# A change to a kernel

A Trainium2 kernel in raw Bass. Each change is traced through the code before it is run; then its result is given, and at the end why.

## The inputs

From the reference program:

~~~python
kernel_name = 'mk_macaron_d2_jaxref_r8_f95d7f'
~~~

The reference program's inputs, by name, type and shape:

~~~text
L0_attn_x: float32 [32, 256, 128]
L0_attn_Wq: float32 [128, 128]
L0_attn_bq: float32 [128]
L0_attn_Wd: float32 [128, 32]
L0_attn_bd: float32 [32]
L0_attn_Wu: float32 [32, 256]
L0_attn_bu: float32 [256]
L0_attn_Wo: float32 [128, 128]
L0_attn_bo: float32 [128]
L0_ffn_weight: float32 [128, 128]
L0_ffn_aux_weight1: float32 [128, 128]
L0_ffn_aux_weight2: float32 [128, 128]
L0_ffn_bias: float32 [128]
L1_attn_Q: float32 [64, 128, 16]
L1_attn_K: float32 [64, 128, 16]
L1_attn_V: float32 [64, 128, 16]
L1_attn_W: float32 [128, 64, 16]
L1_ffn_w_freq_real: float32 [128, 128]
L1_ffn_w_freq_imag: float32 [128, 128]
L1_ffn_bias: float32 [128]
~~~

## The kernel

This version passes the check below. Parts that the changes do not touch are left out, as marked.

~~~python
import concourse.bass as bass
import numpy as np
from concourse import mybir
from contextlib import ExitStack
F32 = mybir.dt.float32
F32R = mybir.dt.float32r
BF16 = mybir.dt.bfloat16
ALU = mybir.AluOpType
ACT = mybir.ActivationFunctionType
AX = mybir.AxisListType
B, T, D = 32, 256, 128
P = 128
TILES = B * T // P
BT = T // P
# ... lines 15 to 20 left out
H, DQ, DV = 16, 64, 64
PAIRS = H // 2
# ... lines 23 to 39 left out
def count(n):
    return n.i * n.step + n.base if isinstance(n, Count) else n
# ... lines 42 to 46 left out
    last = (G - LEAD) // 2
    before = []
# ... lines 49 to 61 left out
        before = stages
# ... lines 63 to 76 left out
def build(nc, x, Wq, bq, Wd, bd, Wu, bu, Wo, bo, W1, W2, W3, ffn_bias, Q, K, V, W, w_re, w_im, fft_bias, dft, out):
    ctx = ExitStack()
    with ctx:
        def sb(name, shape, dt=F32):
            return ctx.enter_context(nc.sbuf_tensor(name, shape, dt))
        def sem(name):
            return ctx.enter_context(nc.semaphore(name))
        x_all = sb("x_all", [P, TILES * D])
        ident = sb("ident", [P, P])
        mask = sb("mask", [P, T])
# ... lines 87 to 94 left out
        space = sb("space", [P, 2 * BT * H * DV + 2 * PAIRS * T])
        q_raw, k_raw, v_raw = (space[0:DQ, k * D * H:(k + 1) * D * H] for k in range(3))
# ... lines 97 to 99 left out
        w23 = sb("w23", [P, D]); wc = sb("wc", [P, D])
        wkv_hi = sb("wkv_hi", [P, 2 * D], F32R); wkv_lo = sb("wkv_lo", [P, 2 * D], F32R)
        wq_hi = sb("wq_hi", [P, D], F32R); wq_lo = sb("wq_lo", [P, D], F32R); bq_col = sb("bq_col", [P, 1])
        abT = sb("abT", [P, 2, D]); circ = sb("circ", [P, D])
        bias_bf = sb("bias_bf", [P, 5 * D], BF16)
        kvrow = sb("kvrow", [1, 2 * D])
        rest = sb("rest", [1, 2, 3 * D])
        wqk_hi = sb("wqk_hi", [P, 2, H * DQ], F32R); wqk_lo = sb("wqk_lo", [P, 2, H * DQ], F32R)
        v_hi = sb("v_hi", [P, H * DV], F32R); v_lo = sb("v_lo", [P, H * DV], F32R)
        wz = sb("wz", [P, PAIRS, D])
        half_neg = sb("half_neg", [P, GT]); eps_t = sb("eps_t", [P, GT])
        bst = sb("bst", [P, 2, GT, 6]); mv = sb("mv", [P, 2, GT, 2])
        veps = sb("veps", [P, 2, GT]); rstd = sb("rstd", [P, 2, GT]); minus_1 = sb("minus_1", [P, GT])
        neg_mean = sb("neg_mean", [P, 2, GT]); shift = sb("shift", [P, 2, GT])
        act_pause = sb("act_pause", [P, 2])
        pause = sb("pause", [P, 7])
        z_bst = sb("z_bst", [P, BT, 6]); z_mv = sb("z_mv", [P, BT, 2]); z_veps = sb("z_veps", [P, BT])
        z_rstd = sb("z_rstd", [P, BT]); z_xn = sb("z_xn", [P, BT * D]); z_xT = sb("z_xT", [P, T])
        xn = sb("xn", [P, 2, GW])
        xT = sb("xT", [P, 2, GW])
        th = sb("th", [P, 2, GW])
        xl_hi = sb("xl_hi", [P, 2, GW], F32R); xl_lo = sb("xl_lo", [P, 2, GW], F32R)
        eq = sb("eq", [P, GW]); rq = sb("rq", [P, GW]); ek = sb("ek", [P, GT, P])
        phq = sb("phq", [P, 2, GW]); phk = sb("phk", [P, GT, P])
        vones = sb("vones", [P, GT, P + 1])
        cbd = sb("cbd", [P, GB, P + H0])
# ... lines 126 to 133 stand in the diff
        vv = space[:, 0:2 * BT * H * DV].rearrange("p (r t n) -> p r t n", r=2, t=BT)
        y_ring = space[:, 2 * BT * H * DV:]
        yT = y_ring.rearrange("p (r a t) -> p r a t", r=2, a=PAIRS)
        ps = ctx.enter_context(nc.psum_tensor("ps", [P, 8, 512], F32))
        in_x = [sem(f"in_x{k}") for k in range(3)]; in_ffn = sem("in_ffn")
        in_small = sem("in_small"); in_bias = sem("in_bias"); in_qk = sem("in_qk"); in_vw = sem("in_vw")
        pool_const = sem("pool_const");
        su_pe = sem("su_pe"); su_ev = sem("su_ev"); su_row = sem("su_row"); bias_ready = sem("bias_ready")
        su_hi = sem("su_hi"); su_lo = sem("su_lo"); w_heads_ready = sem("w_heads_ready")
        stats_done = sem("stats_done"); mv_ready = sem("mv_ready")
        pool_step = sem("pool_step"); rstd_ready = sem("rstd_ready")
        shift_ready = sem("shift_ready"); neg_mean_ready = sem("neg_mean_ready")
        xn_ready = sem("xn_ready"); xn_act_ready = sem("xn_act_ready"); tr_done = sem("tr_done"); xT_ready = sem("xT_ready"); xllo_ready = sem("xllo_ready"); wlin_ready = sem("wlin_ready")
        mm_done = sem("mm_done"); th_ready = sem("th_ready"); x_ready = sem("x_ready")
# ... lines 148 to 154 stand in the diff
        pv_done = sem("pv_done"); y_ready = sem("y_ready")
        v_done = sem("v_done"); v_ready = sem("v_ready"); w_done = sem("w_done")
        xhi_ready = sem("xhi_ready"); xlo_ready = sem("xlo_ready")
        z_stats_done = sem("z_stats_done"); z_mv_ready = sem("z_mv_ready"); z_veps_ready = sem("z_veps_ready")
        z_rstd_ready = sem("z_rstd_ready"); z_xn_ready = sem("z_xn_ready"); z_tr_done = sem("z_tr_done")
        z_xT_ready = sem("z_xT_ready"); out_ready = sem("out_ready"); out_done = sem("out_done")
        block = ctx.enter_context(nc.Block())
        FFN_LOADS, SMALL_LOADS, BIAS_LOADS = 3, 9, 4
        X_LOADS = (0, 2, 5, G)
        def xg(g, t=0, n=GT):
            return x_all[:, bass.ds(count(g * GW + t * D), n * D)]
        def xb(b, t=0, n=BT):
            return x_all[:, bass.ds(count(b * (BT * D) + t * D), n * D)]
        LIN_Q, LIN_KV, LIN_C, LIN_N, LIN_O = 1, 2, 4, 5, 7
        kv = ps[:, LIN_KV:LIN_KV + 2, :].rearrange("p b (t n) -> p (b t) n", n=2 * P)
        num_den = ps[:, LIN_N:LIN_N + 2, :].rearrange("p b (t n) -> p (b t) n", n=2 * P)
        BANK_OUT = 5
        def y_turned(g):
            return LIN_O if isinstance(g, int) and g == G - 1 else 0
        V_BANKS, W_BANKS = (4, 7), (0, 6)
        BANK_QK, BANK_S, BANK_X, BANK_T, BANK_Y = 0, 1, 5, 6, 7
        FIRST_V_BANKS = (BANK_X, BANK_T)
        FFN1, LIN, FFN2, SPEC1 = range(4)
        SOFT = 4 * G
        ACT_TILES = {FFN1: 2, LIN: 3, FFN2: 2, SPEC1: 2}
        X_TURN, LN_TURN, W_TURN, V_TURN, Z_TURN = 2, 4, 3, 6, 6
# ... lines 181 to 185 left out
        def _(sp):
            def tiles_of(a, b0, b1):
                return a[b0:b1].rearrange("b (t p) d -> p (b t) d", p=P)
            for k, w in enumerate((W1, W2, W3)):
# ... lines 190 to 207 left out
        def _(pool):
# ... lines 209 to 219 left out
            nc.gpsimd.affine_select(out=mask[:], in_=mask[:], compare_op=ALU.is_ge, fill=MASKED, base=P,
                                    pattern=[[-1, T]], channel_multiplier=1).then_inc(pool_const, 1)
# ... lines 222 to 276 left out
        def _(dve):
# ... lines 278 to 284 left out
            def split(cur, at, n):
                for part in range(3):
                    piece = bias_bf[32 * part:32 * part + 1, at:at + n]
                    rowstep(nc.vector.tensor_copy(piece, cur))
                    if part < 2:
                        nxt = rest[:, part, 0:n]
                        rowstep(nc.vector.tensor_copy(nxt, piece))
                        rowstep(nc.vector.tensor_tensor(nxt, cur, nxt, ALU.subtract))
# ... lines 293 to 298 left out
            def bias_of_keys_values():
                dve.wait_ge(su_ev, 5)
                nc.vector.tensor_tensor(wkv_lo[:], ps[:, 4, 0:2 * D], wkv_hi[:].bitcast(F32), ALU.subtract)
                nc.vector.tensor_tensor(wq_lo[:], wq_s[:], wq_hi[:].bitcast(F32), ALU.subtract).then_inc(wlin_ready, 1)
# ... lines 303 to 322 left out
            def normalise(n, xs, w, j):
# ... lines 324 to 326 left out
                for t in range(w):
                    last = nc.vector.tensor_scalar(xn[:, j, t * D:(t + 1) * D], xs(t), mv[:, j, t, 0:1],
                                                   rstd[:, j, t:t + 1], ALU.subtract, ALU.mult)
# ... lines 330 to 361 left out
            def x_lin_low(g, j):
# ... lines 363 to 366 left out
                nc.vector.tensor_tensor(xl_lo[:, j, :], ps[:, 0, :], xl_hi[:, j, :].bitcast(F32), ALU.subtract).then_inc(xllo_ready, 1)
# ... lines 368 to 374 left out
                                        c[:, :, P:P + 1].to_broadcast([P, GB, H0]), ALU.mult).then_inc(cbd_ready, 1)
            def z_and_y(g, j):
                dve.wait_ge(nd_done, count(g + 1))
                nc.vector.tensor_scalar(den[:], num_den[:, :, P:P + H0], Z_EPS, None, ALU.add).then_inc(den_ready, 1)
                dve.wait_ge(den_ready, count(g + 1))
                nc.vector.reciprocal(zr[:], den[:]).then_inc(zr_ready, 1)
                dve.wait_ge(zr_ready, count(g + 1))
                if above_0(g):
                    dve.wait_ge(y0t_done, count(g))
                nc.vector.tensor_tensor(y0[:].rearrange("p t (h e) -> p t h e", e=E0),
                                        num_den[:, :, 0:P].rearrange("p t (h e) -> p t h e", e=E0),
                                        zr[:].unsqueeze(3).to_broadcast([P, GT, H0, E0]), ALU.mult).then_inc(y0_ready, 1)
            phases(dve, [[(3, g_norm(FFN1)), (5, g_stats(FFN1)), (0, add_tanh(0))],
                         [(1, context_mask), (1, phi_q), (4, g_norm(LIN)), (5, g_stats(LIN)), (3, x_lin_low), (2, phi_k), (1, z_and_y),
                          (0, add_bank(mm_done, G, lambda j: LIN_O))],
                         [(3, g_norm(FFN2)), (5, g_stats(FFN2)), (0, add_tanh(1))],
                         [(3, g_norm(SPEC1)), (5, g_stats(SPEC1)), (0, add_bank(mm_done, 3 * G, lambda j: BANK_OUT + j))]],
                   early={-2: bias_parts, 1: bias_of_keys_values})
            def ln_soft_stats(b, j):
                stats(b + SOFT, lambda t: xb(b, t, 1), BT, j, 4 * G)
            def ln_soft_norm(b, j):
                normalise(b + SOFT, lambda t: xb(b, t, 1), BT, j)
            def x_low(b, j):
                dve.wait_ge(xhi_ready, count(b + 1))
                nc.vector.tensor_tensor(x_lo[:, j, :], ps[:, BANK_X, 0:T], x_hi[:, j, :].bitcast(F32), ALU.subtract).then_inc(xlo_ready, 1)
            def qk_low(n, j):
# ... lines 401 to 408 stand in the diff
                for h in range(2):
                    dve.wait_ge(s_done, count(2 * n + (1 + h)))
                    nc.vector.memset(pause[:, 2 * j + h:2 * j + h + 1], 0.0)
                    for qt in range(2):
                        w = (qt + 1) * P
                        o = ps[:, BANK_S + 2 * j + h, qt * P:qt * P + w]
                        last = nc.vector.tensor_tensor_reduce(o, o, mask[:, T - w:T], -1.0, -MASKED, ALU.add, ALU.min,
                                                              neg_max[:, j, 2 * h + qt:2 * h + qt + 1])
                    last.then_inc(max_ready, 1)
            def inv_sum(n, j):
                dve.wait_ge(exp_ready, count(2 * n + 2))
                if above_0(n - 1):
                    dve.wait_ge(pn_ready, count(n - 1))
                nc.vector.reciprocal(rinv[:, j, :], rsum[:, j, :]).then_inc(rinv_ready, 1)
            def probs_T(n, j):
                dve.wait_ge(pt_done, count(n + 1))
                if above_0(n - 1):
                    dve.wait_ge(pv_done, count(n - 1))
                nc.vector.tensor_copy(pT[:, j].rearrange("p h b q -> p (h b q)")[:, 0:512],
                                      ps[:, BANK_T, :]).then_inc(pTa_ready, 1)
            def add_z(b, w_after=None):
                dve.wait_ge(w_done, count(b + 1 if w_after is None else w_after))
                nc.vector.tensor_tensor(xb(b), ps[:, BANK_X, 0:BT * D], xb(b), ALU.add).then_inc(x_ready, 1)
            def add_spectral(b, w_after):
                dve.wait_ge(w_done, count(w_after))
                nc.vector.tensor_tensor(xb(b), ps[:, BANK_X, BT * D:], xb(b), ALU.add).then_inc(out_ready, 1)
# ... lines 435 to 445 left out
            def z_norm(b):
                dve.wait_ge(z_rstd_ready, count(b + 1))
                if above_0(b):
                    dve.wait_ge(z_tr_done, count(b))
                for t in range(BT):
                    last = nc.vector.tensor_scalar(z_xn[:, t * D:(t + 1) * D], xb(b, t, 1), z_mv[:, t, 0:1],
                                                   z_rstd[:, t:t + 1], ALU.subtract, ALU.mult)
                last.then_inc(z_xn_ready, 1)
            def qk_weights_low():
                for i in range(4):
                    dve.wait_ge(su_hi, count(i + 1))
                    at = slice(512 * (i % 2), 512 * (i % 2) + 512)
                    nc.vector.scalar_tensor_tensor(out=wqk_lo[:, i // 2, at], in0=ps[:, i, :], scalar=QK_SCALES[i // 2],
                                                   in1=wqk_hi[:, i // 2, at].bitcast(F32),
                                                   op0=ALU.mult, op1=ALU.subtract).then_inc(su_lo, 1)
            def v_low():
                for i in range(2):
                    dve.wait_ge(su_hi, count(4 + i + 1))
                    nc.vector.tensor_tensor(v_lo[:, 512 * i:512 * i + 512], ps[:, V_BANKS[i], :],
                                            v_hi[:, 512 * i:512 * i + 512].bitcast(F32), ALU.subtract).then_inc(su_lo, 1)
            ln_soft_stats(0, 0)
            ln_soft_norm(0, 0)
            ln_soft_stats(1, 1)
            qk_weights_low()
            x_low(0, 0)
            v_low()
            ln_soft_norm(1, 1)
            qk_low(0, 0)
            qk_low(1, 1)
            mask_scores(0, 0)
            mask_scores(1, 1)
            def batch(b, jb, first=False, last=False):
                for p in range(0, PAIRS, 2):
                    n = b * PAIRS + p
                    inv_sum(n, 0)
                    if p == 0 and above_0(b - 1):
                        z_norm(b - 2)
                    if p == LN_TURN and has_batch(b + 2):
                        ln_soft_stats(b + 2, jb)
                    if p == Z_TURN and not first:
                        z_stats(b - 1)
                    if p == X_TURN and not last:
                        x_low(b + 1, 1 - jb)
                    if not (first and p == 0):
                        probs_T(n - 1, 1)
                    if not (last and p == PAIRS - 2):
                        qk_low(n + 2, 0)
                    if p + 1 == LN_TURN + 3 and has_batch(b + 2):
                        ln_soft_norm(b + 2, jb)
                    if not (last and p == PAIRS - 2):
                        qk_low(n + 3, 1)
                    if p + 1 == W_TURN + 2 and not first:
                        add_z(b - 1)
                        if above_0(b - 1):
                            add_spectral(b - 2, b)
                    probs_T(n, 0)
                    inv_sum(n + 1, 1)
                    if not (last and p == PAIRS - 2):
                        mask_scores(n + 2, 0)
                        mask_scores(n + 3, 1)
            batches(dve, batch)
            z_norm(B - 2)
            probs_T(B * PAIRS - 1, 1)
            add_spectral(B - 2, B)
            add_z(B - 1, B + 1)
            z_stats(B - 1)
            z_norm(B - 1)
            add_spectral(B - 1, B + 2)
        @block.scalar
        def _(act):
            for done, dst, src in ((in_bias, rows[:, FFN_B:FFN_B + D], ffn_bias.unsqueeze(0)), (in_small, bq_col[:], bq.unsqueeze(1)),
                                   (in_bias, rows[:, FFT_B:FFT_B + D], fft_bias.unsqueeze(0)),
                                   (in_bias, rows[:, BO_B:BO_B + D], bo.unsqueeze(0)), (in_bias, rows[:, KV_B:KV_B + 2 * D], bu.unsqueeze(0))):
                act.dma_start(dst, src).then_inc(done, 16)
            act.wait_ge(su_pe, 1)
            nc.scalar.copy(wt_s[:, 0:2, :].rearrange("p a d -> p (a d)"), ps[:, 0, 0:2 * D]).then_inc(su_ev, 1)
            act.wait_ge(su_pe, 2)
            nc.scalar.copy(w23[:], ps[:, 2, 0:D]).then_inc(su_ev, 1)
            act.wait_ge(su_pe, 3)
            nc.scalar.copy(wc[:], ps[:, 3, 0:D]).then_inc(su_ev, 1)
            def small_out():
                act.wait_ge(su_pe, 4)
                nc.scalar.copy(wt_s[0:R, 2, :], ps[0:R, 2, 0:D])
                nc.scalar.copy(abT[:, 0, :], ps[:, 3, 0:D])
                nc.scalar.mul(abT[:, 1, :], ps[:, 3, D:2 * D], -1.0).then_inc(su_ev, 1)
                act.wait_ge(su_pe, 5)
                nc.scalar.copy(wkv_hi[:], ps[:, 4, 0:2 * D])
                nc.scalar.copy(wq_hi[:], wq_s[:])
# ... lines 534 to 538 left out
            def v_high():
                for i in range(2):
                    act.wait_ge(su_pe, count(10 + i))
                    nc.scalar.copy(v_hi[:, 512 * i:512 * i + 512], ps[:, V_BANKS[i], :]).then_inc(su_hi, 1)
# ... lines 543 to 546 left out
            def act_norm(phase):
                def f(g, j):
# ... lines 549 to 552 left out
                    nc.scalar.copy(act_pause[:, j:j + 1], shift[:, j, 0:1])
# ... lines 554 to 558 left out
            def xT_out(phase):
                def f(g, j):
# ... lines 561 to 567 left out
                    if phase == LIN:
                        nc.scalar.copy(xl_hi[:, j, :], ps[:, 0, :]).then_inc(xT_ready, 1)
                    else:
                        nc.scalar.copy(xT[:, j, :], ps[:, j, :]).then_inc(xT_ready, 1)
# ... lines 572 to 583 left out
                nc.scalar.activation(ek[:], kv[:, :, 0:P], ACT.Exp, bias=-1.0).then_inc(ek_ready, 1)
            def values_lin(g, j):
                if above_0(g):
                    act.wait_ge(ctx_done, count(g))
                nc.scalar.copy(vones[:, :, 0:P], kv[:, :, P:2 * P]).then_inc(v0_ready, 1)
            def exp_q(g, j):
                act.wait_ge(q_done, count(g + 1))
                if above_0(g):
                    act.wait_ge(phq_ready, count(g))
                nc.scalar.activation(eq[:], ps[:, LIN_Q, :], ACT.Exp, bias=bq_col[:])
                nc.scalar.activation(rq[:], ps[:, LIN_Q, :], ACT.Relu, bias=bq_col[:]).then_inc(eq_ready, 1)
            def y0T_out(g, j):
                act.wait_ge(y0t_done, count(g + 1))
                act.wait_ge(mm_done, count(g + G))
                nc.scalar.copy(yT0[:], ps[:, y_turned(g), :]).then_inc(yT0_ready, 1)
            phases(act, [[(2, xT_out(FFN1)), (3, act_norm(FFN1)), (1, tanh(FFN1, 0))],
                         [(0, y0T_out), (4, act_norm(LIN)), (2, exp_k), (3, xT_out(LIN)), (2, values_lin), (2, exp_q)],
                         [(2, xT_out(FFN2)), (3, act_norm(FFN2)), (1, tanh(FFN2, 1))],
                         [(2, xT_out(SPEC1)), (3, act_norm(SPEC1))]],
                   early={0: small_out})
            def x_high(b, j):
                act.wait_ge(tr_done, count(b + (SOFT + 1)))
                if above_0(2 * PAIRS * (b - 1)):
                    act.wait_ge(s_done, count(2 * PAIRS * (b - 1)))
                nc.scalar.copy(x_hi[:, j, :], ps[:, BANK_X, 0:T]).then_inc(xhi_ready, 1)
            def qk_whole(n):
# ... lines 610 to 626 stand in the diff
                    kept = n - 1 if buf == 0 else n - 3
                    if above_0(kept):
                        act.wait_ge(pt_done, count(kept))
                    if above_0(n - 1):
                        act.wait_ge(rinv_ready, count(n - 1))
                for qt in range(2):
                    w = (qt + 1) * P
                    at = 2 * h + qt
                    dst = pr[:, buf, h, 0, :] if qt == 0 else pr[:, buf, h, 1:3, :].rearrange("p b k -> p (b k)")
                    last = nc.scalar.activation(dst, ps[:, BANK_S + 2 * j + h, qt * P:qt * P + w], ACT.Exp,
                                                bias=neg_max[:, j, at:at + 1], scale=-1.0, accum_out=rsum[:, j, at:at + 1])
                last.then_inc(exp_ready, 1)
            def probs_T(n, j):
                act.wait_ge(pt_done, count(n + 1))
                if above_0(n - 1):
                    act.wait_ge(pv_done, count(n - 1))
                nc.scalar.copy(pT[:, j].rearrange("p h b q -> p (h b q)")[:, 512:768], ps[:, BANK_Y, j * T:(j + 1) * T]).then_inc(pTb_ready, 1)
            def values_out(b, j, c, bank=BANK_X):
                act.wait_ge(v_done, count(4 * b + (c + 1)))
                if c == 0:
                    if above_0(PAIRS * (b - 1)):
                        act.wait_ge(pv_done, count(PAIRS * (b - 1)))
                nc.scalar.copy(vv[:, j, c % 2, 512 * (c // 2):512 * (c // 2) + 512], ps[:, bank, :]).then_inc(v_ready, 1)
            def y_out(b, jb, p, first=False):
                act.wait_ge(pv_done, count(b * PAIRS + p))
                if p == 1 and above_0(b - 1):
                    act.wait_ge(w_done, count(b - 1))
                at = jb * PAIRS + p - 1
                if at > 0:
                    nc.scalar.copy(y_ring[:, (at - 1) * T:(at + 1) * T], ps[:, BANK_Y, :]).then_inc(y_ready, 1)
                else:
                    if not first:
                        nc.scalar.copy(yT[:, 1, PAIRS - 1, :], ps[:, BANK_Y, 0:T])
                    nc.scalar.copy(yT[:, 0, 0, :], ps[:, BANK_Y, T:2 * T]).then_inc(y_ready, 1)
            def last_y_out():
                act.wait_ge(pv_done, B * PAIRS)
                nc.scalar.copy(yT[:, 1, PAIRS - 1, :], ps[:, BANK_Y, 0:T]).then_inc(y_ready, 1)
            def z_xT_out(b, w_after=None):
                act.wait_ge(z_tr_done, count(b + 1))
                if above_0(b):
                    act.wait_ge(w_done, count(b + 1 if w_after is None else w_after))
                nc.scalar.copy(z_xT[:], ps[:, BANK_X, T:2 * T]).then_inc(z_xT_ready, 1)
            qk_weights_high()
            x_high(0, 0)
            v_high()
            w_out()
            qk_whole(0)
            qk_high_even(0, 1)
# ... lines 675 to 680 stand in the diff
                for p in range(0, PAIRS, 2):
                    n = b * PAIRS + p
                    if p > 0:
                        y_out(b, jb, p - 1, first)
                    elif not first:
                        y_out(b - 1, 1 - jb, PAIRS - 1)
                    if not (last and p == PAIRS - 2):
                        qk_whole(n + 2)
                    if p == 0:
                        values_out(b, jb, 2)
                    if p == X_TURN and above_0(b - 1):
                        z_xT_out(b - 2)
                    if p == X_TURN and not last:
                        x_high(b + 1, 1 - jb)
                    if p == V_TURN and not last:
                        values_out(b + 1, 1 - jb, 0)
                    if not (last and p == PAIRS - 2):
                        qk_high_even(n + 2, b * (PAIRS // 2) + (p // 2 + 2))
                    exp_head(n + 1, 1, 0, pr_of(p + 1))
                    if not (first and p == 0):
# ... lines 701 to 706 stand in the diff
                    if p == V_TURN and not last:
                        values_out(b + 1, 1 - jb, 1)
                    probs_T(n, 0)
                    if not (last and p == PAIRS - 2):
                        exp_head(n + 2, 0, 0, 0)
                        exp_head(n + 2, 0, 1, 0)
            batches(act, batch)
            y_out(B - 1, 1, PAIRS - 1)
            z_xT_out(B - 2)
            probs_T(B * PAIRS - 1, 1)
            last_y_out()
            z_xT_out(B - 1, B + 1)
        @block.tensor
        def _(pe):
            mm, tr = nc.tensor.matmul, nc.tensor.transpose
            wu_kv = wu_s[:].rearrange("r (h s e) -> r s h e", s=2, e=E0)
            pe.wait_ge(pool_const, 3)
            pe.wait_ge(in_ffn, 16 * FFN_LOADS)
            tr(ps[:, 0, 0:D], w123_s[:, 0, :], ident[:])
            tr(ps[:, 0, D:2 * D], w123_s[:, 1, :], ident[:]).then_inc(su_pe, 1)
            pe.wait_ge(su_ev, 1)
            mm(ps[:, 2, 0:D], wt_s[:, 1, :], w123_s[:, 2, :], start=True, stop=True).then_inc(su_pe, 1)
            pe.wait_ge(su_ev, 2)
            mm(ps[:, 3, 0:D], wt_s[:, 0, :], w23[:], start=True, stop=True).then_inc(su_pe, 1)
            pe.wait_ge(su_ev, 3)
            def small_products():
# ... lines 733 to 735 left out
                mm(ps[:, 3, 0:D], wre_s[:], cos, start=True, stop=False, skip_group_check=True)
                mm(ps[:, 3, 0:D], wim_s[:], sin, start=False, stop=True, skip_group_check=True)
                mm(ps[:, 3, D:2 * D], wim_s[:], cos, start=True, stop=False, skip_group_check=True)
                mm(ps[:, 3, D:2 * D], wre_s[:], nsin, start=False, stop=True, skip_group_check=True).then_inc(su_pe, 1)
                pe.wait_ge(su_ev, 4)
                for s in range(2):
                    mm(ps[:, 4, s * D:(s + 1) * D], wt_s[0:R, 2, :], wu_kv[:, s], start=True, stop=True)
                for s in range(2):
                    mm(ps[0:1, 7, s * D:(s + 1) * D], bd_s[:], wu_kv[:, s], start=True, stop=True)
                mm(ps[:, 2, D:2 * D], abT[:, 0, :], cos, start=True, stop=False, skip_group_check=True)
                mm(ps[:, 2, D:2 * D], abT[:, 1, :], sin, start=False, stop=True, skip_group_check=True).then_inc(su_pe, 1)
            def qk_weights():
                pe.wait_ge(in_qk, 32)
                for i in range(4):
                    raw = (q_raw, k_raw)[i // 2].rearrange("q (d h) -> q h d", h=H)
                    for h in range(H // 2):
                        last = tr(ps[:, i, h * DQ:(h + 1) * DQ], raw[:, (i % 2) * (H // 2) + h, :], ident[0:DQ, 0:DQ])
# ... lines 753 to 792 left out
            def product(phase, w, bias, freed, before):
                def f(g, j):
# ... lines 795 to 802 left out
                    mm(bank.rearrange("p (t d) -> p t d", d=D), ones_bf[:, 0:P], bias_rows(bias, D), start=True, stop=False,
                       skip_group_check=True)
                    for t in range(GT):
                        last = mm(bank[:, t * D:(t + 1) * D], xT[:, j, t * P:(t + 1) * P], w, start=False, stop=True,
                                  skip_group_check=True)
                    last.then_inc(mm_done, 1)
                return f
            def keys_values(g, j):
# ... lines 811 to 818 left out
                for k in range(2):
                    bank = ps[:, LIN_KV + k, :]
                    mm(bank.rearrange("p (t d) -> p t d", d=2 * D), ones_bf[:, 0:P], bias_rows(KV_B, 2 * D), start=True, stop=False,
                       skip_group_check=True)
                    for t in range(2):
                        at, o = slice((2 * k + t) * P, (2 * k + t + 1) * P), bank[:, t * 2 * D:(t + 1) * 2 * D]
                        mm(o, xl_hi[:, j, at], wkv_hi[:], start=False, stop=False, skip_group_check=True)
                        mm(o, xl_hi[:, j, at], wkv_lo[:], start=False, stop=False, skip_group_check=True)
                        last = mm(o, xl_lo[:, j, at], wkv_hi[:], start=False, stop=True, skip_group_check=True)
                last.then_inc(kv_done, 1)
            def queries(g, j):
# ... lines 830 to 832 left out
                mm(o, wq_hi[:], xl_hi[:, j, :], start=True, stop=False, skip_group_check=True)
                mm(o, wq_hi[:], xl_lo[:, j, :], start=False, stop=False, skip_group_check=True)
                mm(o, wq_lo[:], xl_hi[:, j, :], start=False, stop=True, skip_group_check=True).then_inc(q_done, 1)
            def lin_context(g, j):
# ... lines 837 to 839 left out
                for b in range(GB):
                    for t in range(BT):
                        last = mm(ps[:, LIN_C, b * 2 * P:b * 2 * P + P + 1], phk[:, b * BT + t, :], vones[:, b * BT + t, :],
                                  start=(t == 0), stop=(t == BT - 1))
                last.then_inc(ctx_done, 1)
            def lin_outputs(g, j):
# ... lines 846 to 851 left out
                for t in range(GT):
                    last = mm(num_den[:, t, 0:P + H0], phq[:, j, t * P:(t + 1) * P], cbd[:, t // BT, :],
                              start=True, stop=True, skip_group_check=True)
# ... lines 855 to 864 left out
            def lin_project_out(g, j):
                pe.wait_ge(yT0_ready, count(g + 1))
                pe.wait_ge(x_ready, count(g + G))
                mm(ps[:, LIN_O, :].rearrange("p (t d) -> p t d", d=D), ones_bf[:, 0:P], bias_rows(BO_B, D), start=True, stop=False,
                   skip_group_check=True)
                for t in range(GT):
                    last = mm(ps[:, LIN_O, t * D:(t + 1) * D], yT0[:, t * P:(t + 1) * P], wo_s[:], start=False, stop=True,
                              skip_group_check=True)
                last.then_inc(mm_done, 1)
            phases(pe, [[(2, transpose(FFN1)), (1, product(FFN1, wc[:], FFN_B, th_ready, 0))],
                        [(2, keys_values), (3, transpose(LIN)), (0, lin_project_out), (1, lin_outputs), (2, queries), (2, lin_context),
                         (1, y0_transpose)],
                        [(2, transpose(FFN2)), (1, product(FFN2, wc[:], FFN_B, th_ready, G))],
                        [(2, transpose(SPEC1)), (1, product(SPEC1, circ[:], FFT_B, x_ready, 3 * G))]],
                   early={0: small_products})
            def x_transpose(b, j):
                pe.wait_ge(xn_ready, count(b + (SOFT + 1)))
                for t in range(BT):
                    last = tr(ps[:, BANK_X, t * P:(t + 1) * P], xn[:, j, t * D:(t + 1) * D], ident[:])
                last.then_inc(tr_done, 1)
            def qk_product(n, p, jb, j):
                of_pair = slice(p * 2 * DQ, (p + 1) * 2 * DQ)
                for s in range(2):
                    o = ps[:, BANK_QK, s * T:(s + 1) * T]
                    mm(o, wqk_hi[:, s, of_pair], x_hi[:, jb, :], start=True, stop=False, skip_group_check=True)
                    mm(o, wqk_hi[:, s, of_pair], x_lo[:, jb, :], start=False, stop=False, skip_group_check=True)
                    last = mm(o, wqk_lo[:, s, of_pair], x_hi[:, jb, :], start=False, stop=True, skip_group_check=True)
                last.then_inc(qk_done, 1)
            def scores(n, jb, j):
# ... lines 894 to 908 stand in the diff
                    pe.wait_ge(pTa_ready, count(n))
                for k in range(6):
                    if k == 4 and above_0(n):
                        pe.wait_ge(pTb_ready, count(n))
                        pe.wait_ge(y_ready, count(y_calls))
                    to = ps[:, BANK_T, k * P:(k + 1) * P] if k < 4 else ps[:, BANK_Y, j * T + (k - 4) * P:j * T + (k - 3) * P]
                    last = tr(to, pr[:, buf, k // 3, k % 3, :], ident[:])
                last.then_inc(pt_done, 1)
            def values(b, j, c, bank=BANK_X):
                at = slice(512 * (c // 2), 512 * (c // 2) + 512)
                tok = slice((c % 2) * P, (c % 2 + 1) * P)
                mm(ps[:, bank, :], x_hi[:, j, tok], v_hi[:, at], start=True, stop=False, skip_group_check=True)
                mm(ps[:, bank, :], x_hi[:, j, tok], v_lo[:, at], start=False, stop=False, skip_group_check=True)
                mm(ps[:, bank, :], x_lo[:, j, tok], v_hi[:, at], start=False, stop=True, skip_group_check=True).then_inc(v_done, 1)
            def products(n, p, jb, j, half):
                pe.wait_ge(pTa_ready, count(n + 1))
                pe.wait_ge(pTb_ready, count(n + 1))
                for kt in range(BT):
                    for k in range(2):
                        h = 2 * p + k
                        last = mm(ps[k * DV:(k + 1) * DV, BANK_Y, half * T + kt * P:(half + 1) * T], vv[:, jb, kt, h * DV:(h + 1) * DV],
                                  pT[:, j, k, 0:2, :] if kt == 0 else pT[:, j, k, 2, :], start=(kt == 0), stop=(kt == 1),
                                  skip_group_check=True)
                last.then_inc(pv_done, 1)
            def project_out(b, j, steps, only=False):
                pe.wait_ge(y_ready, count(PAIRS // 2 * (b + 1) + 1))
                for k in range(*steps):
                    t, p = k // PAIRS, k % PAIRS
                    last = mm(ps[:, BANK_X, t * D:(t + 1) * D], yT[:, j, p, t * P:(t + 1) * P], wz[:, p, :],
                              start=(p == 0), stop=(p == PAIRS - 1), skip_group_check=True)
                if (only or not above_0(b)) and steps[1] == BT * PAIRS:
                    last.then_inc(w_done, 1)
            def spectral_transpose(b):
                pe.wait_ge(z_xn_ready, count(b + 1))
                for t in range(BT):
                    last = tr(ps[:, BANK_X, T + t * P:T + (t + 1) * P], z_xn[:, t * D:(t + 1) * D], ident[:])
                last.then_inc(z_tr_done, 1)
            def spectral_product(b):
                o = ps[:, BANK_X, BT * D:]
                mm(o.rearrange("p (t d) -> p t d", d=D), ones_bf[:, 0:P],
                   bias_bf[:, FFT_B:FFT_B + D].unsqueeze(1).to_broadcast([P, BT, D]), start=True, stop=False, skip_group_check=True)
                for t in range(BT):
                    last = mm(o[:, t * D:(t + 1) * D], z_xT[:, t * P:(t + 1) * P], circ[:], start=False, stop=True,
                              skip_group_check=True)
                last.then_inc(w_done, 1)
            qk_weights()
            pe.wait_ge(x_ready, 4 * G)
            x_transpose(0, 0)
            v_weights()
            out_weights()
            pe.wait_ge(su_lo, 4)
            pe.wait_ge(xlo_ready, 1)
            pe.wait_ge(su_ev, 6)
            qk_product(0, 0, 0, 0)
            pe.wait_ge(su_lo, 6)
            values(0, 0, 0)
            pe.wait_ge(su_ev, 7)
            values(0, 0, 1, FIRST_V_BANKS[1])
# ... lines 967 to 972 stand in the diff
                    n, j = b * PAIRS + p, p % 2
# ... lines 974 to 979 stand in the diff
                    if p < 2:
                        pe.wait_ge(v_ready, count(4 * b + (p + 2)))
                        values(b, jb, p + 2)
                    if p == X_TURN:
                        pe.wait_ge(v_ready, count(4 * (b + 1)))
                        if not last:
                            x_transpose(b + 1, 1 - jb)
                        if above_0(b - 1):
                            spectral_transpose(b - 2)
                    if p == W_TURN and not first:
                        if not last:
                            pe.wait_ge(xlo_ready, count(b + 2))
                        if above_0(b - 1):
                            pe.wait_ge(z_xT_ready, count(b - 1))
                    if W_TURN <= p < W_TURN + len(W_STEPS) and not first:
                        project_out(b - 1, 1 - jb, W_STEPS[p - W_TURN])
                    if p == W_TURN + len(W_STEPS) - 1 and above_0(b - 1):
                        spectral_product(b - 2)
                    if p == V_TURN and not last:
                        pe.wait_ge(xlo_ready, count(b + 2))
                        if not first:
                            pe.wait_ge(x_ready, count(b + SOFT))
                        if above_0(b - 1):
                            pe.wait_ge(out_ready, count(b - 1))
                    if p > V_TURN and not last:
                        pe.wait_ge(v_ready, count(4 * (b + 1) + (p - V_TURN)))
                    if p >= V_TURN and not last:
                        values(b + 1, 1 - jb, p - V_TURN)
                    if not (first and p == 0):
                        probs_transpose(n - 1, 1 - j, pr_of(p - 1), b * (PAIRS // 2) + p // 2)
# ... lines 1010 to 1015 stand in the diff
                            products(n - 2, p - 2, jb, 1, 0)
                        elif not first:
                            products(n - 2, PAIRS - 1, 1 - jb, 1, 0)
                        products(n - 1, p - 1, jb, 0, 1)
            batches(pe, batch)
            pe.wait_ge(out_ready, B - 2)
            spectral_transpose(B - 2)
            probs_transpose(B * PAIRS - 1, 1, pr_of(PAIRS - 1), B * PAIRS // 2)
            pe.wait_ge(z_xT_ready, B - 1)
            spectral_product(B - 2)
            products(B * PAIRS - 1, PAIRS - 1, 1, 1, 0)
            pe.wait_ge(out_ready, B - 1)
            project_out(B - 1, 1, (0, BT * PAIRS), only=True)
            spectral_transpose(B - 1)
            pe.wait_ge(z_xT_ready, B)
            spectral_product(B - 1)
_INS = ["L0_attn_x", "L0_attn_Wq", "L0_attn_bq", "L0_attn_Wd", "L0_attn_bd", "L0_attn_Wu", "L0_attn_bu",
        "L0_attn_Wo", "L0_attn_bo", "L0_ffn_weight", "L0_ffn_aux_weight1", "L0_ffn_aux_weight2", "L0_ffn_bias",
        "L1_attn_Q", "L1_attn_K", "L1_attn_V", "L1_attn_W", "L1_ffn_w_freq_real", "L1_ffn_w_freq_imag", "L1_ffn_bias"]
def dft_tables():
    a = 2 * np.pi / D * (np.arange(D)[:, None] * np.arange(D)[None, :] % D)
    return np.concatenate([np.cos(a), np.sin(a), -np.sin(a)], axis=1).astype(np.float32)
def kernel(**inputs):
    import concourse.bacc as bacc
    from concourse.bass_utils import run_bass_kernel_spmd
    nc = bacc.Bacc("TRN2", target_bir_lowering=False, num_devices=1)
# ... lines 1042 to 1048 left out
    args.append(nc.dram_tensor("out", (B, T, D), F32, kind="ExternalOutput").ap())
# ... lines 1050 to 1052 left out
~~~

## The check

Each version is built for the chip and then run in the instruction-level simulator with its race detector on. The run must end, and the outputs must be finite and agree with the reference within bounds. A version can fail by a data race, a semaphore race, a deadlock, NaN or inf, wrong values, a read of memory that it has not written, or a refusal by the build. The simulator fills memory that was never written with NaN and refuses most reads of bytes that still belong to an earlier tile. The race detector takes semaphore waits and drains, with what follows from them, as order. Queue order serves between TensorE's matmuls and transposes, except in the row-tile case below; on another engine it does not order a compute instruction's write after an earlier compute instruction's read, whatever the distance. It also counts as data races, when nothing orders them, two engines on one PSUM bank and 32-partition quadrant, reads included; two matmuls from different row tiles of one tiling mode into one bank and quadrant; and two Pool instructions in which different Q7 cores both read or both write the same 16 partitions, the cores being counted from each operand's start partition. A wait on an engine's compute instruction covers its earlier compute instructions. Most reads of SBUF or PSUM bytes last written under another tensor's name are refused, padding included.

## Change 1, to the kernel above

~~~diff
--- before.py
+++ after.py
@@ -126,8 +126,8 @@
         den = sb("den", [P, GT, H0]); zr = sb("zr", [P, GT, H0])
         y0 = sb("y0", [P, GT, P]); yT0 = sb("yT0", [P, GW])
         x_hi = sb("x_hi", [P, 2, T], F32R); x_lo = sb("x_lo", [P, 2, T], F32R)
-        qk_raw = sb("qk_raw", [P, 2 * T])
-        qk_hi = sb("qk_hi", [P, 2, 2, T], F32R); qk_lo = sb("qk_lo", [P, 2, 2, T], F32R)
+        qk_raw = sb("qk_raw", [P, 2 * T]); qk_odd = sb("qk_odd", [P, 2, P])
+        qk_hi = sb("qk_hi", [P, 2, P + T], F32R); qk_lo = sb("qk_lo", [P, 2, P + T], F32R)
         neg_max = sb("neg_max", [P, 2, 4]); rsum = sb("rsum", [P, 2, 4]); rinv = sb("rinv", [P, 2, 4])
         pr = sb("pr", [P, 3, 2, 3, P])
         pT = sb("pT", [P, 2, 2, 3, P])
@@ -148,7 +148,7 @@
         q_done = sem("q_done"); kv_done = sem("kv_done"); ek_ready = sem("ek_ready"); eq_ready = sem("eq_ready"); v0_ready = sem("v0_ready"); phk_ready = sem("phk_ready"); phq_ready = sem("phq_ready")
         ctx_done = sem("ctx_done"); cbd_ready = sem("cbd_ready"); nd_done = sem("nd_done")
         den_ready = sem("den_ready"); zr_ready = sem("zr_ready"); y0_ready = sem("y0_ready"); y0t_done = sem("y0t_done"); yT0_ready = sem("yT0_ready")
-        qk_done = sem("qk_done"); qk_out = sem("qk_out"); qkhi_ready = sem("qkhi_ready"); qklo_ready = sem("qklo_ready")
+        qk_done = sem("qk_done"); qk_out = sem("qk_out"); odd_ready = sem("odd_ready"); qkhi_ready = sem("qkhi_ready"); qklo_ready = sem("qklo_ready")
         s_done = sem("s_done"); max_ready = sem("max_ready"); exp_ready = sem("exp_ready")
         rinv_ready = sem("rinv_ready"); pn_ready = sem("pn_ready"); pt_done = sem("pt_done")
         pTa_ready = sem("pTa_ready"); pTb_ready = sem("pTb_ready")
@@ -401,8 +401,8 @@
                 dve.wait_ge(qkhi_ready, count(n + 1))
                 if above_0(2 * n - 2):
                     dve.wait_ge(s_done, count(2 * n - 2))
-                nc.vector.tensor_tensor(qk_lo[:, j].rearrange("p s k -> p (s k)"), qk_raw[:] if j == 0 else ps[:, BANK_QK, :],
-                                        qk_hi[:, j].rearrange("p s k -> p (s k)").bitcast(F32), ALU.subtract).then_inc(qklo_ready, 1)
+                nc.vector.tensor_tensor(qk_lo[:, j], qk_raw[:, P:] if j == 0 else ps[:, BANK_QK, P:],
+                                        qk_hi[:, j].bitcast(F32), ALU.subtract).then_inc(qklo_ready, 1)
             def mask_scores(n, j):
                 if above_0(2 * n - 2):
                     dve.wait_ge(exp_ready, count(2 * n - 2))
@@ -610,17 +610,20 @@
                 act.wait_ge(qk_done, count(n + 1))
                 if above_0(n - 1):
                     act.wait_ge(qklo_ready, count(n - 1))
+                    act.wait_ge(s_done, count(2 * n - 2))
                 nc.scalar.copy(qk_raw[:], ps[:, BANK_QK, :]).then_inc(qk_out, 1)
             def qk_high_even(n, evens):
                 act.wait_ge(qk_out, count(evens))
                 if above_0(2 * n - 2):
                     act.wait_ge(s_done, count(2 * n - 2))
-                nc.scalar.copy(qk_hi[:, 0].rearrange("p s k -> p (s k)"), qk_raw[:]).then_inc(qkhi_ready, 1)
+                nc.scalar.copy(qk_hi[:, 0], qk_raw[:, P:]).then_inc(qkhi_ready, 1)
             def qk_high_odd(n):
                 act.wait_ge(qk_done, count(n + 1))
                 if above_0(2 * n - 2):
                     act.wait_ge(s_done, count(2 * n - 2))
-                nc.scalar.copy(qk_hi[:, 1].rearrange("p s k -> p (s k)"), ps[:, BANK_QK, :]).then_inc(qkhi_ready, 1)
+                nc.scalar.copy(qk_hi[:, 1], ps[:, BANK_QK, P:]).then_inc(qkhi_ready, 1)
+            def qk_odd_out():
+                nc.scalar.copy(qk_odd[:], ps[:, BANK_QK, :].rearrange("p (s k) -> p s k", s=2)[:, :, 0:P]).then_inc(odd_ready, 1)
             def exp_head(n, j, h, buf):
                 act.wait_ge(max_ready, count(2 * n + (1 + h)))
                 if h == 0:
@@ -675,6 +678,7 @@
             for c in range(2):
                 values_out(0, 0, c, FIRST_V_BANKS[c])
             qk_high_odd(1)
+            qk_odd_out()
             exp_head(0, 0, 0, 0)
             exp_head(0, 0, 1, 0)
             def batch(b, jb, first=False, last=False):
@@ -701,6 +705,7 @@
                         probs_T(n - 1, 1)
                     if not (last and p == PAIRS - 2):
                         qk_high_odd(n + 3)
+                        qk_odd_out()
                     exp_head(n + 1, 1, 1, pr_of(p + 1))
                     if p == 0:
                         values_out(b, jb, 3)
@@ -894,15 +899,17 @@
                 pe.wait_ge(qklo_ready, count(n + 1))
                 if above_0(2 * n - 2):
                     pe.wait_ge(exp_ready, count(2 * n - 2))
-                for qt in range(2):
-                    w = (qt + 1) * P
-                    for k, (q, key) in enumerate(((qk_hi, qk_hi), (qk_hi, qk_lo), (qk_lo, qk_hi))):
-                        for h in range(2):
-                            of_head = slice(h * DQ, (h + 1) * DQ)
-                            last = mm(ps[:, BANK_S + 2 * j + h, qt * P:qt * P + w], q[of_head, j, 0, qt * P:(qt + 1) * P],
-                                      key[of_head, j, 1, 0:w], start=(k == 0), stop=(k == 2), skip_group_check=True)
-                            if qt == 1 and k == 2:
-                                last.then_inc(s_done, 1)
+                for h in range(2):
+                    of_head = slice(h * DQ, (h + 1) * DQ)
+                    q, key = (qk_raw[of_head, 0:P], qk_raw[of_head, T:T + P]) if j == 0 else (qk_odd[of_head, 0, :], qk_odd[of_head, 1, :])
+                    mm(ps[:, BANK_S + 2 * j + h, 0:P], q, key, start=True, stop=True, skip_group_check=True)
+                for k, (q, key) in enumerate(((qk_hi, qk_hi), (qk_hi, qk_lo), (qk_lo, qk_hi))):
+                    for h in range(2):
+                        of_head = slice(h * DQ, (h + 1) * DQ)
+                        last = mm(ps[:, BANK_S + 2 * j + h, P:P + T], q[of_head, j, 0:P], key[of_head, j, P:],
+                                  start=(k == 0), stop=(k == 2), skip_group_check=True)
+                        if k == 2:
+                            last.then_inc(s_done, 1)
             def probs_transpose(n, j, buf, y_calls):
                 pe.wait_ge(pn_ready, count(n + 1))
                 if above_0(n):
@@ -967,6 +974,7 @@
             pe.wait_ge(qk_out, 1)
             qk_product(1, 1, 0, 1)
             scores(0, 0, 0)
+            pe.wait_ge(odd_ready, 1)
             scores(1, 0, 1)
             def batch(b, jb, first=False, last=False):
                 for p in range(PAIRS):
@@ -974,6 +982,7 @@
                     if not (last and p >= PAIRS - 2):
                         if p % 2 == 0:
                             pe.wait_ge(qklo_ready, count(n + 2))
+                            pe.wait_ge(odd_ready, count(b * (PAIRS // 2) + (p // 2 + 1)))
                         else:
                             pe.wait_ge(qk_out, count(b * (PAIRS // 2) + (p // 2 + 2)))
                         qk_product(n + 2, (p + 2) % PAIRS, jb if p + 2 < PAIRS else 1 - jb, j)
@@ -1010,6 +1019,7 @@
                     if p % 2 == 1:
                         if not (last and p == PAIRS - 1):
                             scores(n + 1, jb if p + 1 < PAIRS else 1 - jb, 0)
+                            pe.wait_ge(odd_ready, count(b * (PAIRS // 2) + (p // 2 + 2)))
                             scores(n + 2, jb if p + 2 < PAIRS else 1 - jb, 1)
                         pe.wait_ge(pTb_ready, count(n))
                         if p > 1:
~~~

### Trace

1. The diff, in order.
 - Buffers: `qk_odd` [P, 2, P] is new; `qk_hi` and `qk_lo` shrink from 2×512 to 2×384 columns.
 - Semaphore `odd_ready` is new.
 - DVE `qk_low`: subtracts over columns 128:512 of `qk_raw` (j = 0) or of PSUM bank 0 (j = 1).
 - ACT `qk_whole`: gains a wait on `s_done`. `qk_high_even` and `qk_high_odd` copy columns 128:512. `qk_odd_out` is new: bank 0 to `qk_odd`, incrementing `odd_ready`.
 - ACT calls: `qk_odd_out()` after `qk_high_odd(1)` and after each `qk_high_odd(n + 3)`.
 - PE `scores`: the qt = 0 block becomes one fp32 matmul per head from `qk_raw` or `qk_odd`; qt = 1 stays as three F32R products, into banks 1 to 4.
 - PE waits: `odd_ready` before `scores(1, 0, 1)`, before even-p `qk_product`, and before the odd `scores` in a batch.

2. Space and layout. Per partition `qk_odd` adds 1024 bytes, while `qk_hi` and `qk_lo` each lose 2·128·4 = 1024 bytes, so the total falls. Bank 0 holds q in 0:256 and k in 256:512, since `o = ps[:, BANK_QK, s * T:(s + 1) * T]`. Columns 128:512 are q tokens 128..255, then k 0..255. In `qk_hi`, 0:P is therefore the second query tile and P: all 256 keys, which the qt = 1 matmuls take. For qt = 0 the operands are `qk_raw[of_head, 0:P]` and `qk_raw[of_head, T:T + P]`: q 0..127 and k 0..127. `qk_odd` takes `[:, :, 0:P]` of each s, the same pieces. Shapes are 384 against 384 for the subtract and the copies. The values come out as intended.

3. Do the new matmuls break accumulation or mix row tiles in a bank? Head 0 reads partitions 0:64 and writes bank 1 + 2j; head 1 reads 64:128 and writes bank 2 + 2j. Each bank has one row tile. The first group is start and stop in a single matmul on 0:128, and the next start is on 128:384. The Trainium skill's PSUM page says a starting matmul clears bits and not data, so the finished first block stays. Both operands are plain fp32. `s_done` still rises twice per pair, once per head on k == 2, issued after the qt = 0 block.

4. Is `qk_raw` overwritten while PE reads it? `scores(n)` for even n reads it. The next writer is `qk_whole(n + 2)`, which waits `s_done` ≥ 2(n+2) − 2 = 2n + 2, exactly the total after `scores(n)`. For n = 0 that is `qk_whole(2)` waiting for 2; for pair 128 it is `qk_whole(130)` waiting for 258. The write precedes the read through `qk_out`, `qkhi_ready` and `qklo_ready` ≥ n + 1. Closed by the added `s_done` wait.

5. Is `qk_odd` ordered between ACT and PE? Pair m (odd) is copied by call (m + 1)/2. Start: `odd_ready` 1 before `scores(1, 0, 1)`. At b = 0, p = 1 PE waits for 0 + 0 + 2 = 2 before `scores(3)`, and (3 + 1)/2 = 2. At b = 3, p = 7, n = 31, it waits 12 + 3 + 2 = 17 before `scores(33)`: (33 + 1)/2 = 17. On reuse, `qk_high_odd(m)` waits `s_done` ≥ 2m − 2, which is `scores(m − 2)` complete, and `qk_odd_out` stands behind that wait on ACT. Both directions hold.

6. Can PE refill bank 0 under the new copy? `qk_product(n + 2)` at even p replaces pair n + 1. At b = 0, p = 0 it waits `odd_ready` ≥ 1, the copy of pair 1; at p = 6 it waits for 4, the copy of pair 7. PE is kept out until the ACT copy is done, and `qklo_ready` ≥ n + 2 keeps it out until DVE is done.

7. Do the added waits form a cycle? `qk_whole(n + 2)` needs `scores(n)`, but ACT has already passed `exp_head(n, ...)`, which needed those scores through `max_ready`. `qk_odd_out` has no wait of its own and follows `qk_high_odd` directly, so each `odd_ready` comes once ACT has passed a wait that the old odd scores depended on too. The last batch skips the same pairs on both sides. No cycle appears.

8. Which other engine touches bank 0 while `qk_odd_out` reads it? On ACT the opening runs `qk_high_odd(1)`, ending `nc.scalar.copy(qk_hi[:, 1], ps[:, BANK_QK, P:]).then_inc(qkhi_ready, 1)`, then at once `nc.scalar.copy(qk_odd[:], ps[:, BANK_QK, :]...).then_inc(odd_ready, 1)`. On DVE, `qk_low(1, 1)` waits `qkhi_ready` ≥ 2 (`s_done` is not waited for, as 2n − 2 = 0) and then reads `ps[:, BANK_QK, P:]` on all 128 partitions. The second `qkhi_ready` increment comes from the first ACT copy, before the second ACT copy has completed. That increment releases DVE just as ACT goes on to `qk_odd_out`.

9. Is there an edge that separates these two reads? DVE before ACT could come from a wait by ACT on `qklo_ready` 2 before `qk_odd_out`, but the function has no wait. ACT before DVE could come from a DVE wait on `odd_ready`, but only PE waits on it. Since `qkhi_ready` is attached to the earlier copy, it covers nothing after it. The pair stays unordered. The different columns do not help: the PSUM page of the Trainium skill states that ScalarE-read with VectorE-read on one bank and quadrant collides even at disjoint columns, and the check counts reads against reads.

10. Does it recur? In batch 0 at p = 0, `qk_high_odd(3)` then `qk_odd_out()` on ACT meets `qk_low(3, 1)` on DVE, released by `qkhi_ready` 4. Its `s_done` ≥ 4 wait was also met by ACT's own earlier wait, so it adds no order. Every odd pair has it. Even pairs do not, because DVE reads `qk_raw` there.

11. Weighing: values, counts, buffer reuse and the PE waits hold, and no hang shows. The one fault is the unordered pair of bank 0 reads by ScalarE and VectorE over all four quadrants, present from the first odd pair on. The forecast is a report of a PSUM bank conflict.

Verdict before the run: it fails with a data race (chance of passing: 4 in 100).

### Result

The version failed with a data race.

~~~text
PsumBankConflict: PSUM bank conflict (core 0): DVE READ(ps) and the earlier Activation READ(ps) both use PSUM bank 0, partitions 0-31, and nothing orders them: the earlier instruction is Activation instruction #413 and engine DVE is only synchronized with Activation instructions through #412.
Prior Instruction I-4206 : ACT TensorCopy out=[dt.float32@qk_odd_set:[[256, 128], [1, 256]]] in=[dt.float32@ps_set:[[4096, 128], [256, 2], [1, 128]]]  update:S[odd_ready]++1
Current Instruction I-2239 : DVE TensorTensor wait:S[qkhi_ready]>=2 out=[dt.float32r@qk_lo_set+384:[[768, 128], [1, 384]]] in=[dt.float32@ps_set+128:[[4096, 128], [1, 384]], dt.float32@qk_hi_set+384:[[768, 128], [1, 384]]] op=AluOpType.subtract  update:S[qklo_ready]++1
~~~

## Trying a fix

Steps 8 to 10 found this fault. Activation instruction #413 is the `qk_odd` copy that increments `odd_ready`, and DVE is `qk_low(1, 1)`, released by `qkhi_ready` >= 2, which covers Activation only through #412. The repair must complete both ACT reads of bank 0 before the increment that releases DVE.

~~~diff
--- before.py
+++ after.py
@@ -622,7 +622,6 @@
                 if above_0(2 * n - 2):
                     act.wait_ge(s_done, count(2 * n - 2))
+                nc.scalar.copy(qk_odd[:], ps[:, BANK_QK, :].rearrange("p (s k) -> p s k", s=2)[:, :, 0:P]).then_inc(odd_ready, 1)
                 nc.scalar.copy(qk_hi[:, 1], ps[:, BANK_QK, P:]).then_inc(qkhi_ready, 1)
-            def qk_odd_out():
-                nc.scalar.copy(qk_odd[:], ps[:, BANK_QK, :].rearrange("p (s k) -> p s k", s=2)[:, :, 0:P]).then_inc(odd_ready, 1)
             def exp_head(n, j, h, buf):
                 act.wait_ge(max_ready, count(2 * n + (1 + h)))
@@ -679,5 +678,4 @@
                 values_out(0, 0, c, FIRST_V_BANKS[c])
             qk_high_odd(1)
-            qk_odd_out()
             exp_head(0, 0, 0, 0)
             exp_head(0, 0, 1, 0)
@@ -706,5 +704,4 @@
                     if not (last and p == PAIRS - 2):
                         qk_high_odd(n + 3)
-                        qk_odd_out()
                     exp_head(n + 1, 1, 1, pr_of(p + 1))
                     if p == 0:
~~~

The `qk_odd` copy now stands behind the same `qk_done` and `s_done` waits but before the copy that raises `qkhi_ready`, so DVE's wait covers both ACT reads of bank 0, in the opening and in every batch. `odd_ready` still rises once per odd pair and space is unchanged. The s_done wait still protects `qk_odd` from being overwritten early. The remaining risk is a fault hidden behind the first report, such as a semaphore race on `odd_ready` or in left-out lines. Chance of passing: 89 in 100.

The patched version passed the check.

The run confirms that, with both ACT copies ahead of `qkhi_ready`, the check finds no further fault; it was not run on a chip. The patch cures the fault and keeps the whole change. "The repair must complete both ACT reads" is too strong: a DVE wait on `odd_ready` in `qk_low` for odd pairs would also order them.

## Why change 1 failed

The rule that decides the case is that ScalarE and VectorE may not be in one PSUM bank and quadrant unordered, reads included; it stands in the check and on the Trainium skill's PSUM page. Before the change ACT read bank 0 once per odd pair, and that copy carried the increment that released DVE.

A chip can be harmed: the page measured ScalarE-read against VectorE-read, disjoint columns included, as raising `PSUM_COLLISION` (status 1004) and mostly returning wrong data when the accesses overlap. This kernel on a chip: not run.

The trace in hindsight. The forecast was right, and by the real cause. Steps 8 and 9 decided it, and both hold. Recounted: `odd_ready` 17 for pair 33, 12 + 3 + 2; `s_done` 258 for `qk_whole(130)`; and the space change, plus 1024 and minus 2048 bytes. Step 10's recurrence for later odd pairs follows from the code but is not named by the message. The patched version keeps the `qk_raw` reuse, the shapes, the PE waits and the `odd_ready` counts, and still makes the `qk_odd` copy on ACT behind the same waits, so its pass supports steps 2 to 7 for that order of the copies. The definitions of `above_0` and `batches` are left out; the trace read them by name, as a test for a value above zero and as the loop over the batches.

To carry over. When a second read of a PSUM bank is added behind an instruction whose increment releases another engine onto that bank, check that the added read and the other engine's access to the same bank and quadrant are ordered, in either direction; disjoint columns and read-only access do not separate ScalarE from VectorE.
